# A change to a kernel

A Trainium2 kernel in raw Bass. Each change is traced through the code before it is run; then its result is given, and at the end why.

## The inputs

The reference program's inputs, by name, type and shape:

~~~text
x: float32 [64, 64, 128]
ctx_1024: float32 [64, 64, 128]
mask_BxS2_ik0: int32 [64, 64]
mask_BxS2_ik1: int32 [64, 64]
L0_attn_W_qkva: float32 [384, 128]
L0_attn_gamma: float32 [128]
L0_xattn_ln_l_w: float32 [128]
L0_xattn_ln_l_b: float32 [128]
L0_xattn_ln_c_w: float32 [128]
L0_xattn_ln_c_b: float32 [128]
L0_xattn_Wq: float32 [128, 1024]
L0_xattn_Wkv: float32 [128, 2048]
L0_xattn_Wo: float32 [1024, 128]
L0_xattn_bo: float32 [128]
L0_ffn_Wr: float32 [128, 8]
L0_ffn_W1: float32 [8, 128, 512]
L0_ffn_b1: float32 [8, 512]
L0_ffn_W2: float32 [8, 512, 128]
L0_ffn_b2: float32 [8, 128]
L1_attn_x_proj_mu: float32 [128]
L1_attn_xl_w1: float32 [32, 128]
L1_attn_xl_w2: float32 [160, 32]
L1_attn_xl_b2: float32 [160]
L1_attn_x_out_w: float32 [128, 160]
L1_attn_x_bias: float32 [5, 128]
L1_attn_r_w: float32 [64, 128]
L1_attn_w_w1: float32 [64, 128]
L1_attn_w_w2: float32 [64, 64]
L1_attn_w_b: float32 [64]
L1_attn_k_w: float32 [64, 128]
L1_attn_v_w: float32 [128, 128]
L1_attn_g_w: float32 [128, 128]
L1_attn_bonus: float32 [4, 16]
L1_attn_gn_weight: float32 [128]
L1_attn_gn_bias: float32 [128]
L1_attn_o_w: float32 [128, 128]
L1_xattn_igate_w: float32 [4, 384]
L1_xattn_igate_b: float32 [4]
L1_xattn_fgate_w: float32 [4, 384]
L1_xattn_fgate_b: float32 [4]
L1_xattn_out_w: float32 [128]
L1_ffn_weight: float32 [128, 128]
L2_attn_W_dkv: float32 [128, 32]
L2_attn_W_uk: float32 [32, 512]
L2_attn_W_uv: float32 [32, 512]
L2_attn_W_dq: float32 [128, 64]
L2_attn_W_uq: float32 [64, 512]
L2_attn_W_qr: float32 [64, 256]
L2_attn_W_kr: float32 [128, 32]
L2_attn_W_out: float32 [512, 128]
L2_attn_idx_wq: float32 [128, 256]
L2_attn_idx_wk: float32 [128, 64]
L2_attn_idx_w: float32 [4]
L2_attn_raw_delta: float32 [16]
L2_xattn_w_q: float32 [128, 128]
L2_xattn_w_kv: float32 [128, 256]
L2_xattn_w_proj: float32 [128, 128]
L2_xattn_b_proj: float32 [128]
L2_xattn_g_x: float32 [128]
L2_xattn_b_x: float32 [128]
L2_xattn_g_kv: float32 [128]
L2_xattn_b_kv: float32 [128]
L2_ffn_gate_w: float32 [8, 128]
L2_ffn_w1: float32 [8, 352, 128]
L2_ffn_w3: float32 [8, 352, 128]
L2_ffn_w2: float32 [8, 128, 352]
L3_attn_Wq: float32 [128, 128]
L3_attn_bq: float32 [128]
L3_attn_Wk: float32 [128, 128]
L3_attn_bk: float32 [128]
L3_attn_Wv: float32 [128, 128]
L3_attn_bv: float32 [128]
L3_attn_Wo: float32 [128, 128]
L3_attn_bo: float32 [128]
L3_xattn_Wq: float32 [128, 128]
L3_xattn_bq: float32 [128]
L3_xattn_Wk: float32 [128, 128]
L3_xattn_bk: float32 [128]
L3_xattn_Wv: float32 [128, 128]
L3_xattn_bv: float32 [128]
L3_ffn_W_experts: float32 [8, 128, 128]
L3_ffn_b_experts: float32 [8, 128]
L3_ffn_W_router: float32 [8, 128]
L3_ffn_b_router: float32 [8]
~~~

## The kernel

This version passes the check below. Parts that the changes do not touch are left out, as marked.

~~~python
from contextlib import ExitStack
import numpy as np
import concourse.bass as bass
from concourse import mybir
F32 = mybir.dt.float32
I32 = mybir.dt.int32
ALU = mybir.AluOpType
ACT = mybir.ActivationFunctionType
AX = mybir.AxisListType
B, T, D = 64, 64, 128
G = 512
NB = G // T
NT = G // 128
TURNS = B * T // (2 * G)
S = (0, 1)
# ... lines 16 to 18 left out
        self.sem, self.names, self.done = sem, list(names), 0
        self.number = {n: k for k, n in enumerate(self.names)}
        assert len(self.number) == len(self.names)
    def at(self, name, s):
        return 2 * self.number[name] + s + 1
    def one(self, name, s):
        assert self.done == 2 * self.number[name] + s, (name, s, self.names[self.done // 2], self.done % 2)
        self.done += 1
        return 1
# ... lines 28 to 36 left out
    at, n = {}, 0
    for name, w in table:
        at[name] = (n, w)
# ... lines 40 to 46 left out
def constants():
# ... lines 48 to 71 left out
    even = p[p % 2 == 0]
# ... lines 73 to 78 left out
class Core:
# ... lines 80 to 86 left out
        self.psum = [[ctx.enter_context(nc.psum_tensor(f"psum{s}{k}", [128, G], F32)) for k in range(4)] for s in S]
# ... lines 88 to 91 left out
    def const(self, name, rows=slice(0, 128)):
        o, w = CONST_AT[name]
        return self.c[rows, o:o + w]
    def weight(self, name, rows=slice(0, 128)):
        if name in self.moe_at:
            o, w = self.moe_at[name]
            return self.moe[rows, o:o + w]
        o, w = self.w_at[name]
        return self.w[rows, o:o + w]
    def steps(self, name, parts):
        sem = self.ctx.enter_context(self.nc.semaphore(name))
        self.sems.append(sem)
        return Steps(sem, many(*parts))
    def b(self, name, s, rows=slice(0, 128)):
        if name[0] == "t":
            return self.wide(s, int(name[1:]), 1, rows)
        return self.buf[name][s][rows, :]
    def wide(self, s, j, n, rows=slice(0, 128)):
        return self.buf["tmp"][s][rows, j * G:(j + n) * G]
# ... lines 111 to 114 left out
class Norm:
    PE, DVE, ACT = ("mean", "var"), ("xc", "h"), ("sq", "ln", "rstd")
    def __init__(self, core, sub, src="x", out="h"):
        self.k, self.sub, self.src, self.out = core, sub, src, out
# ... lines 119 to 223 left out
            eng.tensor_tensor_scan(k.b("t5", s), k.b("t4", s), k.psum[s][2][:], 0.0, ALU.mult, ALU.add)\
# ... lines 225 to 227 left out
            eng.tensor_tensor(k.b("t5", s), k.b("t5", s), k.psum[s][0][:], ALU.mult)\
# ... lines 229 to 251 left out
class TwiceNorm(Norm):
    PE = Norm.PE
    ACT = (*Norm.ACT, "r2", "ln2", "rstd2")
    DVE = (*Norm.DVE, "var2", "lat", "latb")
    def __init__(self, core, sub, w, b):
        super().__init__(core, sub)
        self.w, self.bias = w, b
# ... lines 259 to 288 left out
class L0Xattn(Sub):
# ... lines 290 to 306 left out
    def pe_program(self, eng):
        k, u = self.k, self
        self.norm.pe(eng)
        for hh in range(2):
# ... lines 311 to 330 left out
            for j in range(4 * hh, 4 * hh + 4):
# ... lines 332 to 340 left out
                for s in S:
# ... lines 342 to 345 left out
                    for h in range(8):
                        half = slice(64 * (h % 2), 64 * (h % 2) + 64)
# ... lines 348 to 400 left out
    def dve_program(self, eng):
# ... lines 402 to 406 left out
        for hh in range(2):
# ... lines 408 to 412 left out
            for j in range(4 * hh, 4 * hh + 4):
# ... lines 414 to 421 left out
                outs = lambda s, c: k.psum[s][2 + c][:, 0:260].rearrange("p (h c) -> p h c", c=65)
# ... lines 423 to 430 left out
                        eng.tensor_tensor(k.b("t14", s)[:, c * 256:(c + 1) * 256].rearrange("p (h c) -> p h c", c=64),
                                          outs(s, c)[:, :, 0:64],
                                          k.small[s][:, 4 * c:4 * c + 4].unsqueeze(2).broadcast_to([128, 4, 64]),
                                          ALU.mult).then_inc(u.dve.sem, u.dve.one(f"{name}{j}", s))
# ... lines 435 to 443 left out
class Gate:
    PE, ACT = ("logit",), ("gexp",)
    DVE = ("glogit", "gmax", "gsub", "gsum", "grecip", "gprob", "gm0", "ge0", "gkey0", "gmk0", "gsel0", "grest",
           "gm1", "ge1", "gkey1", "gmk1", "gsel1", "gboth", "gate")
    def __init__(self, core, sub, weight, bias=None):
        self.k, self.sub, self.weight, self.bias = core, sub, weight, bias
# ... lines 450 to 524 left out
class L0Ffn(Sub):
# ... lines 526 to 569 left out
            mm.then_inc(u.pe.sem, u.pe.one("fill", s))
# ... lines 571 to 575 left out
                        eng.wait_ge(u.act.sem, u.act.at("fill", s))
# ... lines 577 to 609 left out
    def act_program(self, eng):
# ... lines 611 to 613 left out
        for s in S:
            eng.wait_ge(u.pe.sem, u.pe.at("htok", s))
            eng.copy(k.b("t6", s), k.psum[s][0][:]).then_inc(u.act.sem, u.act.one("htok", s))
        for s in S:
            eng.wait_ge(u.pe.sem, u.pe.at("gt", s))
            eng.copy(k.b("t7", s, slice(0, 80)), k.psum[s][1][0:80, :]).then_inc(u.act.sem, u.act.one("gt", s))
        for s in S:
            eng.wait_ge(u.pe.sem, u.pe.at("fill", s))
            for b in range(2):
                to = self.places().rearrange("p (e s t b c) -> p e s t b c", e=8, s=2, t=NT, b=2)[:, :, s, :, b, :]
                ins = eng.copy(to, k.psum[s][2 + b][:, 0:320].rearrange("p (t e c) -> p e t c", t=NT, e=8))
            ins.then_inc(u.act.sem, u.act.one("fill", s))
        for j in range(self.E // 2):
            for odd in range(2):
                e = 2 * j + odd
                eng.wait_ge(u.pe.sem, u.pe.at(f"up{j}", odd))
                for c in range(self.HID):
                    ins = eng.activation(self.hidden(odd)[:, c * 160:(c + 1) * 160],
                                         k.psum[odd][c // 3][:, c % 3 * 160:(c % 3 + 1) * 160], ACT.Relu,
                                         bias=k.weight("l0f_b1")[:, e * 4 + c:e * 4 + c + 1])
                ins.then_inc(u.act.sem, u.act.one(f"relu{j}", odd))
# ... lines 635 to 639 left out
    def dve_program(self, eng):
# ... lines 641 to 656 left out
            eng.tensor_tensor(hot("t5", s), hot("t4", s), over(self.gate.g(s, 1)), ALU.mult)\
               .then_inc(u.dve.sem, u.dve.one("gated", s))
        for j in range(self.E // 2):
            for odd in range(2):
                e = 2 * j + odd
                eng.wait_ge(u.pe.sem, u.pe.at(f"down{j}", odd))
                eng.tensor_scalar(self.results().rearrange("p (b e c) -> p b e c", e=8, c=10)[:, :, e, :],
                                  k.psum[odd][2][:, 0:160].rearrange("p (b c) -> p b c", c=10),
                                  k.weight("l0f_b2")[:, e:e + 1], None, ALU.add).then_inc(u.dve.sem, u.dve.one(f"y{j}", odd))
# ... lines 666 to 668 left out
class GroupNorm:
    PE, ACT, DVE = ("gmean", "gvar"), ("gsq", "gln", "grstd"), ("gxc", "gn")
    def __init__(self, core, sub, src, ready):
        self.k, self.sub, self.src, self.ready = core, sub, src, ready
# ... lines 673 to 682 left out
    def act(self, eng):
        k, u = self.k, self.sub
        for s in S:
            eng.wait_ge(u.dve.sem, u.dve.at("gxc", s))
            eng.activation(k.b("t13", s), k.b("t12", s), ACT.Square).then_inc(u.act.sem, u.act.one("gsq", s))
# ... lines 688 to 691 left out
        for s in S:
            eng.wait_ge(u.act.sem, u.act.at("gln", s))
            eng.activation(k.b("t13", s), k.b("t13", s), ACT.Exp, scale=-0.5).then_inc(u.act.sem, u.act.one("grstd", s))
# ... lines 695 to 705 left out
class L1Xattn(Sub):
    def __init__(self, core, prev):
# ... lines 708 to 713 left out
        self.gn = GroupNorm(core, self, "t11", lambda eng, s: eng.wait_ge(self.dve.sem, self.dve.at("out", s)))
    def pe_program(self, eng):
        k, u = self.k, self
        self.norm.pe(eng)
        for bank, name in ((0, "ig"), (1, "fg")):
# ... lines 719 to 726 left out
        for s in S:
            eng.wait_ge(u.dve.sem, u.dve.at("m", s))
            for h, t, b in place:
# ... lines 730 to 732 left out
                eng.matmul(out, k.b("t5", s, rows)[:, at:at + T], k.const("row32", rows), start=True, stop=False,
                           tile_position=pos)
                mm = eng.matmul(out, k.const("negrow32", rows), k.b("t6", s, rows)[:, at:at + T], start=False, stop=True,
                                tile_position=pos)
            mm.then_inc(u.pe.sem, u.pe.one("logd", s))
        for s in S:
            for h, t, b in place:
                rows, at = slice(32 * h, 32 * h + 32), t * 128 + b * T
                mm = eng.matmul(k.psum[s][h][b * T:(b + 1) * T, 256 + t * T:256 + (t + 1) * T],
                                k.b("c", s, rows)[:, at:at + T], k.b("h", s, rows)[:, at:at + T], start=True, stop=True,
                                tile_position=(32 * h, 64 * b))
            mm.then_inc(u.pe.sem, u.pe.one("qk", s))
        for s in S:
            eng.wait_ge(u.dve.sem, u.dve.at("c", s))
            eng.wait_ge(k.ctok_in[s], 16)
            for h, t, b in place:
                rows, cols = slice(64 * b, 64 * b + 64), slice((h * NT + t) * T, (h * NT + t + 1) * T)
                weights = k.wide(s, 8, 2, rows)[:, cols]
                heads = slice(32 * h, 32 * h + 32)
# ... lines 752 to 757 left out
    def act_program(self, eng):
# ... lines 759 to 763 left out
        for s in S:
            eng.wait_ge(u.act.sem, u.act.at("fabs", s))
            eng.activation(k.b("t3", s), k.b("t3", s), ACT.Exp, scale=-1.0).then_inc(u.act.sem, u.act.one("fexp", s))
        for s in S:
            eng.wait_ge(u.act.sem, u.act.at("fexp", s))
            eng.activation(k.b("t3", s), k.b("t3", s), ACT.Ln, bias=1.0).then_inc(u.act.sem, u.act.one("fln", s))
        for s in S:
            eng.wait_ge(u.dve.sem, u.dve.at("csm", s))
            eng.activation(k.b("t7", s), k.b("t7", s), ACT.Exp, scale=-1.0).then_inc(u.act.sem, u.act.one("expnm", s))
        for s in S:
            eng.wait_ge(u.dve.sem, u.dve.at("dmin", s))
            eng.activation(k.wide(s, 8, 2), k.wide(s, 8, 2), ACT.Exp).then_inc(u.act.sem, u.act.one("dexp", s))
# ... lines 776 to 782 left out
    def dve_program(self, eng):
# ... lines 784 to 798 left out
            eng.tensor_scalar(k.b("t5", s), k.psum[s][0][:], k.weight("l1x_igb"), None, ALU.add)\
# ... lines 800 to 834 left out
        for s in S:
            eng.wait_ge(u.dve.sem, u.dve.at("norme", s))
            eng.reciprocal(k.b("t10", s), k.b("t10", s)).then_inc(u.dve.sem, u.dve.one("nrec", s))
        for s in S:
            eng.wait_ge(u.dve.sem, u.dve.at("nrec", s))
            tile = lambda name, b: k.b(name, s).rearrange("p (t b q) -> p t b q", b=2, q=T)[:, :, b, :]
            for b in range(2):
                ins = eng.tensor_tensor(tile("t11", b), k.psum[s][b][:, 0:256].rearrange("p (t q) -> p t q", q=T),
# ... lines 843 to 849 left out
class L3Xattn(Sub):
    def __init__(self, core, prev):
        super().__init__(core, prev)
        self.pe = core.steps("l3x_pe", [*Norm.PE, "k", "v", "q", "score", "turn", "pv"])
        self.act = core.steps("l3x_act", [*Norm.ACT, "ks", "vs", "exp", "probs"])
        self.dve = core.steps("l3x_dve", ["fill", "fillneg", *Norm.DVE, "qs", "masked", "max", "sub", "sum", "recip", "scaled", "x"])
        self.norm = Norm(core, self)
    def pe_program(self, eng):
# ... lines 858 to 875 left out
        for s in S:
            eng.wait_ge(u.act.sem, u.act.at("ks", s))
            eng.wait_ge(u.dve.sem, u.dve.at("qs", s))
            for t in range(NT):
                for b in range(2):
                    at = t * 128 + b * T
                    mm = eng.matmul(k.psum[s][2][b * T:(b + 1) * T, t * T:(t + 1) * T], k.b("t5", s)[:, at:at + T],
                                    k.b("t6", s)[:, at:at + T], start=True, stop=True)
            mm.then_inc(u.pe.sem, u.pe.one("score", s))
        for s in S:
            eng.wait_ge(u.dve.sem, u.dve.at("scaled", s))
            for tp in range(2):
                mm = eng.transpose(k.psum[s][0][:, tp * 128:(tp + 1) * 128], k.b("t11", s)[:, tp * 128:(tp + 1) * 128],
                                   k.const("ident"))
            mm.then_inc(u.pe.sem, u.pe.one("turn", s))
        for s in S:
            eng.wait_ge(u.act.sem, u.act.at("probs", s))
            eng.wait_ge(u.act.sem, u.act.at("vs", s))
# ... lines 894 to 900 left out
            mm.then_inc(u.pe.sem, u.pe.one("pv", s))
    def act_program(self, eng):
        k, u = self.k, self
        self.norm.act(eng)
        for s in S:
            eng.wait_ge(u.pe.sem, u.pe.at("k", s))
            eng.activation(k.b("t6", s), k.psum[s][2][:], ACT.Identity, bias=k.weight("l3x_bk"))\
               .then_inc(u.act.sem, u.act.one("ks", s))
        for s in S:
            eng.wait_ge(u.pe.sem, u.pe.at("v", s))
            eng.copy(k.b("t7", s), k.psum[s][3][:]).then_inc(u.act.sem, u.act.one("vs", s))
        for s in S:
            eng.wait_ge(u.dve.sem, u.dve.at("sub", s))
            eng.activation(k.b("t11", s)[:, 0:256], k.b("t11", s)[:, 0:256], ACT.Exp).then_inc(u.act.sem, u.act.one("exp", s))
        for s in S:
            eng.wait_ge(u.pe.sem, u.pe.at("turn", s))
            eng.copy(k.b("t12", s)[:, 0:256], k.psum[s][0][:, 0:256]).then_inc(u.act.sem, u.act.one("probs", s))
    def dve_program(self, eng):
        k, u = self.k, self
        for s in S:
            eng.wait_ge(k.mask_in[s], 80)
            eng.tensor_scalar(k.fill1[s][:], k.fill1[s][:].bitcast(I32), 0.0, 1.0, ALU.not_equal, ALU.subtract)\
               .then_inc(u.dve.sem, u.dve.one("fill", s))
        for s in S:
            eng.wait_ge(u.dve.sem, u.dve.at("fill", s))
            eng.tensor_scalar(k.fill1[s][:], k.fill1[s][:], 3e38, None, ALU.mult).then_inc(u.dve.sem, u.dve.one("fillneg", s))
        self.norm.dve(eng)
        for s in S:
            eng.wait_ge(u.pe.sem, u.pe.at("q", s))
            eng.tensor_scalar(k.b("t5", s), k.psum[s][0][:], k.weight("l3x_bq"), None, ALU.add)\
               .then_inc(u.dve.sem, u.dve.one("qs", s))
        w = lambda s: k.b("t11", s)[:, 0:256]
        tiles = lambda s: w(s).rearrange("p (t j) -> p t j", j=T)
        for s in S:
            eng.wait_ge(u.pe.sem, u.pe.at("score", s))
            eng.wait_ge(u.dve.sem, u.dve.at("fillneg", s))
            eng.scalar_tensor_tensor(w(s), k.psum[s][2][:, 0:256], 128 ** -0.5, k.fill1[s][:], ALU.mult, ALU.add)\
               .then_inc(u.dve.sem, u.dve.one("masked", s))
        for s in S:
            eng.wait_ge(u.dve.sem, u.dve.at("masked", s))
            eng.tensor_reduce(k.small[s][:, 0:4], tiles(s), AX.X, ALU.max).then_inc(u.dve.sem, u.dve.one("max", s))
        for s in S:
            eng.wait_ge(u.dve.sem, u.dve.at("max", s))
            eng.tensor_tensor(tiles(s), tiles(s), k.small[s][:, 0:4].unsqueeze(2).broadcast_to([128, 4, T]), ALU.subtract)\
               .then_inc(u.dve.sem, u.dve.one("sub", s))
        for s in S:
            eng.wait_ge(u.act.sem, u.act.at("exp", s))
            eng.tensor_reduce(k.small[s][:, 4:8], tiles(s), AX.X, ALU.add).then_inc(u.dve.sem, u.dve.one("sum", s))
        for s in S:
            eng.wait_ge(u.dve.sem, u.dve.at("sum", s))
            eng.reciprocal(k.small[s][:, 8:12], k.small[s][:, 4:8]).then_inc(u.dve.sem, u.dve.one("recip", s))
        for s in S:
            eng.wait_ge(u.dve.sem, u.dve.at("recip", s))
            eng.tensor_tensor(tiles(s), tiles(s), k.small[s][:, 8:12].unsqueeze(2).broadcast_to([128, 4, T]), ALU.mult)\
               .then_inc(u.dve.sem, u.dve.one("scaled", s))
        for s in S:
            eng.wait_ge(u.pe.sem, u.pe.at("pv", s))
            for t2 in range(2):
                to = k.b("x", s).rearrange("p (a t n) -> p a t n", t=2, n=128)[:, :, t2, :]
                ins = eng.scalar_tensor_tensor(to, k.psum[s][1 + t2][:, 0:256].rearrange("p (a n) -> p a n", n=128),
                                               k.weight("l3x_bv"), to, ALU.add, ALU.add)
            ins.then_inc(u.dve.sem, u.dve.one("x", s))
class Attention16:
# ... lines 964 to 1058 stand in the diff
            keys_ready(eng, s)
            eng.tensor_tensor(k.wide(s, 7, 4).rearrange("p (b h j) -> p b h j", h=4, j=T),
# ... lines 1061 to 1098 stand in the diff
               .then_inc(u.dve.sem, u.dve.one("x", s))
class L2Xattn(Sub):
    def __init__(self, core, prev):
# ... lines 1102 to 1108 stand in the diff
        k, u = self.k, self
        self.norm.pe(eng)
        for s in S:
            eng.wait_ge(u.dve.sem, u.dve.at("latb", s))
            eng.matmul(k.psum[s][0][:], k.weight("l2x_wq"), k.b("t3", s), start=True, stop=True)\
               .then_inc(u.pe.sem, u.pe.one("q", s))
        for s in S:
            eng.wait_ge(u.dve.sem, u.dve.at("kvn", s))
            eng.matmul(k.psum[s][2][:], k.weight("l2x_wkv")[:, 0:D], k.b("t4", s), start=True, stop=True)\
               .then_inc(u.pe.sem, u.pe.one("k", s))
        for s in S:
            eng.wait_ge(u.act.sem, u.act.at("qs", s))
        self.att.pe(eng)
    def act_program(self, eng):
        k, u = self.k, self
        self.norm.act(eng)
        for s in S:
            eng.wait_ge(u.pe.sem, u.pe.at("q", s))
            eng.copy(k.b("t5", s), k.psum[s][0][:]).then_inc(u.act.sem, u.act.one("qs", s))
        self.att.act(eng)
    def dve_program(self, eng):
        k, u = self.k, self
        for s in S:
            eng.wait_ge(k.mask_in[s], 80)
            eng.tensor_scalar(k.fill0[s][:], k.fill0[s][:].bitcast(I32), 0.0, 1.0, ALU.not_equal, ALU.subtract)\
               .then_inc(u.dve.sem, u.dve.one("fill", s))
        for s in S:
            eng.wait_ge(u.dve.sem, u.dve.at("fill", s))
            eng.tensor_scalar(k.fill0[s][:], k.fill0[s][:], 1e9, None, ALU.mult)\
               .then_inc(u.dve.sem, u.dve.one("fillneg", s))
        for s in S:
            eng.tensor_scalar(k.keymask[s][:], k.keymask[s][:].bitcast(I32), 0.0, None, ALU.not_equal)\
               .then_inc(u.dve.sem, u.dve.one("keymask", s))
        self.norm.dve(eng)
        for s in S:
            eng.tensor_scalar(k.b("t4", s), k.b("cn", s), k.weight("l2x_gkv"), k.weight("l2x_bkv"),
                              ALU.mult, ALU.add).then_inc(u.dve.sem, u.dve.one("kvn", s))
        for s in S:
            eng.wait_ge(u.pe.sem, u.pe.at("k", s))
            eng.wait_ge(u.dve.sem, u.dve.at("keymask", s))
            eng.tensor_tensor(k.b("t6", s), k.psum[s][2][:], k.keymask[s][:], ALU.mult)\
               .then_inc(u.dve.sem, u.dve.one("ks", s))
        self.att.dve(eng, lambda eng, s: eng.wait_ge(u.dve.sem, u.dve.at("ks", s)))
class L3Attn(Sub):
    def __init__(self, core, prev):
# ... lines 1154 to 1160 stand in the diff
        k, u = self.k, self
        self.norm.pe(eng)
        for bank, name, w in ((0, "q", k.weight("l3a_wq")), (1, "qr", k.rotated[:, 0:D]), (2, "k", k.weight("l3a_wk")),
                              (3, "kr", k.rotated[:, D:2 * D])):
            for s in S:
                if name == "q":
                    eng.wait_ge(u.dve.sem, u.dve.at("h", s))
                eng.matmul(k.psum[s][bank][:], w, k.b("h", s), start=True, stop=True)\
                   .then_inc(u.pe.sem, u.pe.one(name, s))
        self.att.pe(eng)
    def act_program(self, eng):
        self.norm.act(eng)
        self.att.act(eng)
    def dve_program(self, eng):
        k, u = self.k, self
        self.norm.dve(eng)
        over = lambda table: k.const(table).unsqueeze(1).broadcast_to([128, NB, T])
        for bank, a, out, part, bias, rbias in ((0, "q", "t5", "t4", "l3a_bq", 0), (2, "k", "t6", "t7", "l3a_bk", 1)):
            for s in S:
                eng.wait_ge(u.pe.sem, u.pe.at(a, s))
                eng.scalar_tensor_tensor(per_batch(k.b(out, s)), per_batch(k.psum[s][bank][:]), k.weight(bias),
                                         over("rcos"), ALU.add, ALU.mult).then_inc(u.dve.sem, u.dve.one(a + "c", s))
            for s in S:
                eng.wait_ge(u.pe.sem, u.pe.at(a + "r", s))
                eng.scalar_tensor_tensor(per_batch(k.b(part, s)), per_batch(k.psum[s][bank + 1][:]),
                                         k.rot_bias[:, rbias:rbias + 1], over("rsin"), ALU.add, ALU.mult)\
                   .then_inc(u.dve.sem, u.dve.one(a + "s", s))
            for s in S:
                eng.wait_ge(u.dve.sem, u.dve.at(a + "s", s))
                eng.tensor_tensor(k.b(out, s), k.b(out, s), k.b(part, s), ALU.add)\
                   .then_inc(u.dve.sem, u.dve.one(a + "rope", s))
        self.att.dve(eng, lambda eng, s: eng.wait_ge(u.dve.sem, u.dve.at("krope", s)))
class L2Attn(Sub):
    ROPE = ["q0", "q1", "q2", "q3", "k", "ks"]
    def __init__(self, core, prev):
        super().__init__(core, prev)
        rope = self.ROPE
        pe = [*Norm.PE, "ckv", "cq"] + ["r_" + n for n in rope] + [f"{a}{p}" for p in range(4) for a in "qk"]
        act = [*Norm.ACT, "ckv", "cq"] + [f"{a}_{n}" for n in rope for a in ("abs", "exp", "ln")] + [f"q{p}" for p in range(4)]
        dve = [*Norm.DVE] + [n for r in rope for n in (f"mu_{r}", f"rot_{r}")] + ["kr"] + [f"k{p}" for p in range(4)]
        for t in range(4):
            pe += [f"v{t}_0", f"v{t}_1", f"score{t}", f"turn{t}", f"pv{t}", f"back{t}"]
            act += [f"v{t}_0", f"exp{t}", f"probs{t}", f"outs{t}"]
            dve += [f"v{t}_1", f"max{t}", f"sub{t}", f"recip{t}", f"out{t}"]
        self.pe = core.steps("l2a_pe", pe + ["wo"])
        self.act = core.steps("l2a_act", act)
        self.dve = core.steps("l2a_dve", dve + ["x"])
        self.norm = Norm(core, self)
    QR = ("t0", "t1", "t13", "t14")
    def pe_program(self, eng):
# ... lines 1211 to 1220 left out
        for j, n in enumerate(self.ROPE):
# ... lines 1222 to 1246 left out
        for t in range(4):
            for b in range(2):
                for s in S:
# ... lines 1250 to 1252 left out
                    elif b == 0:
                        eng.wait_ge(u.act.sem, u.act.at(f"outs{t - 1}", s))
# ... lines 1255 to 1257 left out
                    for h2 in range(2):
                        mm = eng.matmul(k.psum[s][1 + 2 * b][64 * h2:64 * h2 + 64, :], ckv(s)[:, at:at + T],
                                        k.weight("l2a_uv", slice(0, 32)), start=True, stop=True)
                    mm.then_inc(u.pe.sem, u.pe.one(f"v{t}_{b}", s))
            for s in S:
# ... lines 1263 to 1266 left out
                for h in range(8):
                    half = slice(64 * (h % 2), 64 * (h % 2) + 64)
                    for b in range(2):
                        at = t * 128 + b * T
                        out = k.psum[s][2 * (h % 2)][b * T:(b + 1) * T, h // 2 * T:(h // 2 + 1) * T]
                        eng.matmul(out, k.b(f"t{5 + h // 2}", s, half)[:, at:at + T],
                                   k.b(f"t{9 + h // 2}", s, half)[:, at:at + T], start=True, stop=False)
                        mm = eng.matmul(out, k.b(self.QR[h // 2], s, half)[:, at:at + T],
                                        k.b("t4", s, half)[:, at:at + T], start=False, stop=True)
                mm.then_inc(u.pe.sem, u.pe.one(f"score{t}", s))
            for s in S:
                eng.wait_ge(u.act.sem, u.act.at(f"exp{t}", s))
                for p in range(4):
                    mm = eng.transpose(k.psum[s][1][:, p * 128:(p + 1) * 128],
                                       k.b("t15", s)[:, p * 128:(p + 1) * 128], k.const("ident"))
                mm.then_inc(u.pe.sem, u.pe.one(f"turn{t}", s))
            for s in S:
                eng.wait_ge(u.act.sem, u.act.at(f"probs{t}", s))
                eng.wait_ge(u.dve.sem, u.dve.at(f"v{t}_1", s))
                for h in range(8):
                    half = slice(64 * (h % 2), 64 * (h % 2) + 64)
# ... lines 1288 to 1292 left out
                mm.then_inc(u.pe.sem, u.pe.one(f"pv{t}", s))
            for s in S:
# ... lines 1295 to 1298 left out
                mm.then_inc(u.pe.sem, u.pe.one(f"back{t}", s))
        for s in S:
# ... lines 1301 to 1304 left out
            mm.then_inc(u.pe.sem, u.pe.one("wo", s))
    def act_program(self, eng):
        k, u = self.k, self
        self.norm.act(eng)
        for s in S:
            eng.wait_ge(u.pe.sem, u.pe.at("ckv", s))
            eng.copy(k.b("t2", s, slice(0, 32)), k.psum[s][2][0:32, :]).then_inc(u.act.sem, u.act.one("ckv", s))
        for s in S:
            eng.wait_ge(u.pe.sem, u.pe.at("cq", s))
            eng.copy(k.b("t3", s, slice(0, 64)), k.psum[s][3][0:64, :]).then_inc(u.act.sem, u.act.one("cq", s))
        for j, n in enumerate(self.ROPE):
# ... lines 1316 to 1320 left out
            for s in S:
                eng.wait_ge(u.act.sem, u.act.at("abs_" + n, s))
                eng.activation(k.b(part, s), k.b(part, s), ACT.Exp, scale=-1.0).then_inc(u.act.sem, u.act.one("exp_" + n, s))
            for s in S:
                eng.wait_ge(u.act.sem, u.act.at("exp_" + n, s))
                eng.activation(k.b(part, s), k.b(part, s), ACT.Ln, bias=1.0).then_inc(u.act.sem, u.act.one("ln_" + n, s))
        for p in range(4):
            for s in S:
                eng.wait_ge(u.pe.sem, u.pe.at(f"q{p}", s))
                eng.wait_ge(u.dve.sem, u.dve.at("kr", s))
                eng.copy(k.b(f"t{5 + p}", s), k.psum[s][p % 2][:]).then_inc(u.act.sem, u.act.one(f"q{p}", s))
        for t in range(4):
# ... lines 1333 to 1336 left out
            for s in S:
                eng.wait_ge(u.dve.sem, u.dve.at(f"sub{t}", s))
                eng.activation(k.b("t15", s), k.b("t15", s), ACT.Exp, scale=96 ** -0.5)\
                   .then_inc(u.act.sem, u.act.one(f"exp{t}", s))
            for s in S:
                eng.wait_ge(u.pe.sem, u.pe.at(f"turn{t}", s))
                eng.copy(k.b("t3", s), k.psum[s][1][:]).then_inc(u.act.sem, u.act.one(f"probs{t}", s))
            for s in S:
                eng.wait_ge(u.pe.sem, u.pe.at(f"back{t}", s))
                eng.copy(k.wide(s, 5, 4).rearrange("p (q n) -> p q n", n=G)[:, :, t * 128:(t + 1) * 128],
                         k.psum[s][1][:].rearrange("p (q n) -> p q n", n=128)).then_inc(u.act.sem, u.act.one(f"outs{t}", s))
    def dve_program(self, eng):
# ... lines 1349 to 1362 left out
        for s in S:
            eng.wait_ge(u.dve.sem, u.dve.at("rot_ks", s))
            eng.tensor_tensor(k.b("t4", s), k.b("t15", s), k.b("t5", s), ALU.add).then_inc(u.dve.sem, u.dve.one("kr", s))
# ... lines 1366 to 1369 left out
        for t in range(4):
# ... lines 1371 to 1375 left out
            heads = lambda bank: bank[:, 0:256].rearrange("p (q j) -> p q j", j=T)
            sm = lambda s, c: k.small[s][:, 0:16].rearrange("p (a q o) -> p a q o", a=2, o=2)[:, :, :, c]
            mine = lambda s, c: k.b("t15", s).rearrange("p (q o j) -> p q o j", o=2, j=T)[:, :, c, :]
            for s in S:
                eng.wait_ge(u.pe.sem, u.pe.at(f"score{t}", s))
# ... lines 1381 to 1383 left out
            for s in S:
                eng.wait_ge(u.dve.sem, u.dve.at(f"max{t}", s))
                if t:
                    eng.wait_ge(u.pe.sem, u.pe.at(f"back{t - 1}", s))
# ... lines 1388 to 1390 left out
                ins.then_inc(u.dve.sem, u.dve.one(f"sub{t}", s))
            outs = lambda s, c: k.psum[s][2 + c][:, 0:260].rearrange("p (q c) -> p q c", c=65)
            for s in S:
                eng.wait_ge(u.pe.sem, u.pe.at(f"pv{t}", s))
                for c in range(2):
                    ins = eng.reciprocal(sm(s, c)[:, 1], outs(s, c)[:, :, 64])
                ins.then_inc(u.dve.sem, u.dve.one(f"recip{t}", s))
            for s in S:
                eng.wait_ge(u.dve.sem, u.dve.at(f"recip{t}", s))
# ... lines 1400 to 1403 left out
        for s in S:
            eng.wait_ge(u.pe.sem, u.pe.at("wo", s))
            eng.tensor_tensor(k.b("x", s), k.psum[s][0][:], k.b("x", s), ALU.add).then_inc(u.dve.sem, u.dve.one("x", s))
class L1Attn(Sub):
# ... lines 1408 to 1446 left out
        for name, bank, w, x, ready in (("r", 2, "l1a_r", "t7", "in0"), ("ww1", 3, "l1a_ww1", "t8", "in1"),
                                        ("k", 1, "l1a_k", "t9", "in2"), ("ww2", 0, None, None, None),
                                        ("v", 2, "l1a_v", "t10", "in3"), ("g", 3, "l1a_g", "t11", "in4")):
# ... lines 1450 to 1489 left out
    def act_program(self, eng):
# ... lines 1491 to 1497 left out
        for s in S:
            eng.wait_ge(u.pe.sem, u.pe.at("x0", s))
            eng.activation(k.b("t5", s), k.psum[s][0][:], ACT.Tanh, bias=k.weight("l1a_b2")).then_inc(u.act.sem, u.act.one("x1", s))
        for s in S:
            eng.wait_ge(u.pe.sem, u.pe.at("x0e", s))
            eng.activation(k.b("t6", s, slice(0, 32)), k.psum[s][1][0:32, :], ACT.Tanh,
                           bias=k.weight("l1a_b2e", slice(0, 32))).then_inc(u.act.sem, u.act.one("x1e", s))
        for s in S:
            eng.wait_ge(u.pe.sem, u.pe.at("r", s))
            eng.copy(k.b("t3", s), k.psum[s][2][:]).then_inc(u.act.sem, u.act.one("r", s))
# ... lines 1508 to 1526 left out
            eng.activation(k.b("t11", s), k.psum[s][3][:], ACT.Silu).then_inc(u.act.sem, u.act.one("silu", s))
# ... lines 1528 to 1558 left out
            eng.wait_ge(u.act.sem, u.act.at("ks", s))
            eng.tensor_copy(late("t13", s), early("t9", s)).then_inc(u.dve.sem, u.dve.one("ksh", s))
        for s in S:
            eng.scalar_tensor_tensor(k.b("t14", s), k.b("t3", s), k.weight("l1a_bonus"), k.b("t9", s), ALU.mult, ALU.mult)\
# ... lines 1563 to 1565 left out
            eng.tensor_copy(late("t15", s), early("t10", s)).then_inc(u.dve.sem, u.dve.one("xv", s))
        for s in S:
            eng.wait_ge(u.pe.sem, u.pe.at("bonus", s))
            eng.wait_ge(u.act.sem, u.act.at("vs", s))
            eng.tensor_tensor(k.b("t14", s), k.b("t8", s), k.psum[s][0][:], ALU.mult).then_inc(u.dve.sem, u.dve.one("bv", s))
# ... lines 1571 to 1576 left out
                eng.tensor_tensor(k.b(w, s), k.b("t13", s), k.psum[s][j % 2][:], ALU.mult).then_inc(u.dve.sem, u.dve.one(f"kv{j}", s))
# ... lines 1578 to 1795 left out
def small(k, ctx):
# ... lines 1797 to 1799 left out
    k.vbd = [t(f"vbd{s}", 2 * 8 * 18) for s in S]
    k.fill0 = [t(f"fill0_{s}", 256) for s in S]
# ... lines 1802 to 1809 left out
    k.small = [t(f"small{s}", 64) for s in S]
    k.keymask = [t(f"keymask{s}", G) for s in S]
# ... lines 1812 to 1825 left out
def setup_vector(k, eng, pe, dve, act):
# ... lines 1827 to 1852 left out
        rows, part = slice(32 * g, 32 * g + 32), 1 + g % 2
# ... lines 1854 to 1859 left out
        for h2 in range(2):
# ... lines 1861 to 1864 left out
    for odd in range(2):
        for h in range(4):
            to = k.vexp[:].rearrange("p (v r) -> p v r", v=16)[:, :, odd * 64 + h * 16:odd * 64 + h * 16 + 16]
# ... lines 1868 to 1871 left out
def pad(a, rows=128):
# ... lines 1873 to 1877 left out
def weight_layouts(i):
# ... lines 1879 to 1897 left out
    wide = lambda w: np.repeat(w.reshape(4, 3, 128).transpose(2, 1, 0), 32, axis=2).reshape(128, 384)
# ... lines 1899 to 1933 left out
        sem = lambda n: ctx.enter_context(nc.semaphore(n))
# ... lines 1935 to 2033 left out
    at, n = zip(*[columns([(name, a.shape[1]) for name, a in p]) for p in packs])
# ... lines 2035 to 2051 left out
~~~

## The check

Each version is built for the chip and then run in the instruction-level simulator with its race detector on. The run must end, and the outputs must be finite and agree with the reference within bounds. A version can fail by a data race, a semaphore race, a deadlock, NaN or inf, wrong values, a read of memory that it has not written, or a refusal by the build. The simulator fills memory that was never written with NaN and refuses most reads of bytes that still belong to an earlier tile.

## Change 1, to the kernel above

~~~diff
--- before.py
+++ after.py
@@ -964,95 +964,178 @@
     def __init__(self, core, sub, masked, scale, values, value_w, value_bias, out_w, out_bias):
         self.k, self.sub, self.masked, self.scale = core, sub, masked, scale
         self.values, self.value_w, self.value_bias, self.out_w, self.out_bias = values, value_w, value_bias, out_w, out_bias
-    PE = [n for j in range(8) for n in ([f"v{j}"] if j % 2 == 0 else []) + [f"score{j}", f"turn{j}", f"pv{j}"]
-          + ([f"back{j}"] if j % 2 else [])] + ["wo"]
-    ACT = [n for j in range(8) for n in ([f"vs{j}"] if j % 2 == 0 else []) + [f"exp{j}", f"probs{j}"]
-           + ([f"outs{j}"] if j % 2 else [])]
-    DVE = ["spread"] + [n for j in range(8) for n in (f"fill{j}", f"max{j}", f"sub{j}", f"recip{j}", f"out{j}")] + ["x"]
+    PE = ["v0", "even0", "odd0"] + [
+        n for j in range(8)
+        for n in ([f"even{j + 1}", f"odd{j + 1}"] if j < 7 else []) + ([f"back{j - 1}"] if j in (2, 4, 6) else [])
+        + ([f"v{j + 1}"] if j in (1, 3, 5) else []) + [f"turn{j}", f"pv{j}"]] + ["back7", "wo"]
+    ACT = ["vs0", "exp0"] + [
+        n for j in range(8)
+        for n in [f"probs{j}"] + ([f"outs{j - 1}"] if j in (2, 4, 6) else []) + ([f"exp{j + 1}"] if j < 7 else [])
+        + ([f"vs{j + 1}"] if j in (1, 3, 5) else [])] + ["outs7"]
+    @staticmethod
+    def dve_steps(masked):
+        soft = lambda j: ([f"fill{j}"] if masked else []) + [f"max{j}", f"sub{j}"]
+        return ["spread"] + soft(0) + [n for j in range(8) for n in ([f"recip{j - 1}", f"out{j - 1}"] if j else [])
+                                       + (soft(j + 1) if j < 7 else [])] + ["recip7", "out7", "x"]
+    def exps(self, s, j):
+        return self.k.b("t15" if j % 2 else "t11", s)
+    def pe_scores(self, eng, j):
+        k, u = self.k, self.sub
+        t, half = j // 2, j % 2
+        for odd, name in enumerate(("even", "odd")):
+            g = 2 * half + odd
+            rows = slice(32 * g, 32 * g + 32)
+            for s in S:
+                if odd:
+                    eng.wait_ge(u.pe.sem, u.pe.at(f"even{j}", s))
+                elif j:
+                    eng.wait_ge(u.dve.sem, u.dve.at(f"fill{j - 1}" if self.masked else f"sub{j - 1}", s))
+                for b in range(2):
+                    at = t * 128 + b * T
+                    mm = eng.matmul(k.psum[s][0][b * T:(b + 1) * T, odd * 256:odd * 256 + 256], k.b("t5", s, rows)[:, at:at + T],
+                                    k.wide(s, 7, 4, rows)[:, (2 * t + b) * 256:(2 * t + b + 1) * 256],
+                                    start=True, stop=True, tile_position=(32 * g, 64 * b))
+                mm.then_inc(u.pe.sem, u.pe.one(f"{name}{j}", s))
+    def pe_values(self, eng, j):
+        k, u = self.k, self.sub
+        vw = k.weight(self.value_w[0])[:, self.value_w[1]:self.value_w[1] + D]
+        for s in S:
+            if j >= 4:
+                eng.wait_ge(u.act.sem, u.act.at(f"outs{j - 3}", s))
+            elif j:
+                eng.wait_ge(u.act.sem, u.act.at("vs0", s))
+            else:
+                eng.wait_ge(u.dve.sem, u.dve.at("spread", s))
+            for b in range(2):
+                at = (j // 2) * 128 + b * T
+                for h2 in range(2):
+                    mm = eng.matmul(k.psum[s][3][64 * h2:64 * h2 + 64, b * 128:(b + 1) * 128],
+                                    k.b(self.values, s)[:, at:at + T], vw, start=True, stop=True)
+            mm.then_inc(u.pe.sem, u.pe.one(f"v{j}", s))
+    def pe_back(self, eng, j):
+        k, u = self.k, self.sub
+        for s in S:
+            eng.wait_ge(u.dve.sem, u.dve.at(f"out{j}", s))
+            eng.wait_ge(u.act.sem, u.act.at(f"vs{j - 1}", s))
+            eng.transpose(k.psum[s][3][:, 0:128], k.b("t13", s)[:, 0:128], k.const("ident"))\
+               .then_inc(u.pe.sem, u.pe.one(f"back{j}", s))
     def pe(self, eng):
         k, u = self.k, self.sub
-        vw = k.weight(self.value_w[0])[:, self.value_w[1]:self.value_w[1] + D]
+        self.pe_values(eng, 0)
+        self.pe_scores(eng, 0)
         for j in range(8):
-            t, half = j // 2, j % 2
-            if half == 0:
-                for s in S:
-                    if j >= 2:
-                        eng.wait_ge(u.act.sem, u.act.at(f"probs{j - 1}", s))
-                        eng.wait_ge(u.pe.sem, u.pe.at(f"pv{j - 1}", s))
-                    else:
-                        eng.wait_ge(u.dve.sem, u.dve.at("spread", s))
-                    for b in range(2):
-                        at = t * 128 + b * T
-                        for h2 in range(2):
-                            mm = eng.matmul(k.psum[s][1][64 * h2:64 * h2 + 64, b * 128:(b + 1) * 128],
-                                            k.b(self.values, s)[:, at:at + T], vw, start=True, stop=True)
-                    mm.then_inc(u.pe.sem, u.pe.one(f"v{j}", s))
-            for s in S:
-                eng.wait_ge(u.dve.sem, u.dve.at(f"sub{j - 1}" if j else "spread", s))
-                if half == 0 and j:
-                    eng.wait_ge(u.act.sem, u.act.at(f"outs{j - 1}", s))
-                for g in (2 * half, 2 * half + 1):
-                    rows = slice(32 * g, 32 * g + 32)
-                    for b in range(2):
-                        at = t * 128 + b * T
-                        mm = eng.matmul(k.psum[s][2 * (g % 2)][b * T:(b + 1) * T, 0:256], k.b("t5", s, rows)[:, at:at + T],
-                                        k.wide(s, 7, 4, rows)[:, (2 * t + b) * 256:(2 * t + b + 1) * 256],
-                                        start=True, stop=True, tile_position=(32 * g, 64 * b))
-                mm.then_inc(u.pe.sem, u.pe.one(f"score{j}", s))
+            half = j % 2
+            if j < 7:
+                self.pe_scores(eng, j + 1)
+            if j in (2, 4, 6):
+                self.pe_back(eng, j - 1)
+            if j in (1, 3, 5):
+                self.pe_values(eng, j + 1)
             for s in S:
                 eng.wait_ge(u.act.sem, u.act.at(f"exp{j}", s))
                 for p in range(4):
                     mm = eng.transpose(k.psum[s][1][:, p * 128:(p + 1) * 128],
-                                       k.b("t11", s)[:, p * 128:(p + 1) * 128], k.const("ident"))
+                                       self.exps(s, j)[:, p * 128:(p + 1) * 128], k.const("ident"))
                 mm.then_inc(u.pe.sem, u.pe.one(f"turn{j}", s))
             for s in S:
                 eng.wait_ge(u.act.sem, u.act.at(f"probs{j}", s))
-                if half == 0 and j:
+                if j:
                     eng.wait_ge(u.dve.sem, u.dve.at(f"out{j - 1}", s))
                 vbd = k.vbd[s].ap().rearrange("p (b q c) -> p b q c", b=2, c=18)
                 for p in range(4):
                     for b in range(2):
-                        mm = eng.matmul(k.psum[s][3][b * T:(b + 1) * T, half * 72 + p * 18:half * 72 + (p + 1) * 18],
+                        mm = eng.matmul(k.psum[s][2][b * T:(b + 1) * T, half * 72 + p * 18:half * 72 + (p + 1) * 18],
                                         k.b("t12", s)[:, p * 128 + b * T:p * 128 + (b + 1) * T],
                                         vbd[:, b, 4 * half + p, :], start=True, stop=True)
                 mm.then_inc(u.pe.sem, u.pe.one(f"pv{j}", s))
-            if half:
-                for s in S:
-                    eng.wait_ge(u.dve.sem, u.dve.at(f"out{j}", s))
-                    eng.transpose(k.psum[s][0][:, 0:128], k.b("t13", s)[:, 0:128], k.const("ident"))\
-                       .then_inc(u.pe.sem, u.pe.one(f"back{j}", s))
+        self.pe_back(eng, 7)
         for s in S:
             eng.wait_ge(u.act.sem, u.act.at("outs7", s))
             eng.matmul(k.psum[s][1][:], k.weight(self.out_w), k.b("t14", s), start=True, stop=True)\
                .then_inc(u.pe.sem, u.pe.one("wo", s))
+    def act_exp(self, eng, j):
+        k, u = self.k, self.sub
+        for s in S:
+            eng.wait_ge(u.dve.sem, u.dve.at(f"sub{j}", s))
+            eng.activation(self.exps(s, j), self.exps(s, j), ACT.Exp, scale=1.0 if self.masked else self.scale)\
+               .then_inc(u.act.sem, u.act.one(f"exp{j}", s))
+    def act_values(self, eng, j):
+        k, u = self.k, self.sub
+        for s in S:
+            eng.wait_ge(u.pe.sem, u.pe.at(f"v{j}", s))
+            if j:
+                eng.wait_ge(u.pe.sem, u.pe.at(f"pv{j - 1}", s))
+            for h2 in range(2):
+                rows = slice(64 * h2, 64 * h2 + 64)
+                ins = eng.copy(k.vbd[s][rows, :].rearrange("p (q c) -> p q c", c=18)[:, :, 9 * h2:9 * h2 + 8],
+                               k.psum[s][3][rows, 0:256].rearrange("p (q c) -> p q c", c=16)[:, :, 8 * h2:8 * h2 + 8])
+            ins.then_inc(u.act.sem, u.act.one(f"vs{j}", s))
+    def act_outs(self, eng, j):
+        k, u = self.k, self.sub
+        for s in S:
+            eng.wait_ge(u.pe.sem, u.pe.at(f"back{j}", s))
+            to = k.b("t14", s)[:, (j // 2) * 128:(j // 2 + 1) * 128]
+            if self.value_bias:
+                ins = eng.activation(to, k.psum[s][3][:, 0:128], ACT.Identity, bias=k.weight(self.value_bias))
+            else:
+                ins = eng.copy(to, k.psum[s][3][:, 0:128])
+            ins.then_inc(u.act.sem, u.act.one(f"outs{j}", s))
     def act(self, eng):
         k, u = self.k, self.sub
+        self.act_values(eng, 0)
+        self.act_exp(eng, 0)
         for j in range(8):
-            t, half = j // 2, j % 2
-            if half == 0:
-                for s in S:
-                    eng.wait_ge(u.pe.sem, u.pe.at(f"v{j}", s))
-                    for h2 in range(2):
-                        rows = slice(64 * h2, 64 * h2 + 64)
-                        ins = eng.copy(k.vbd[s][rows, :].rearrange("p (q c) -> p q c", c=18)[:, :, 9 * h2:9 * h2 + 8],
-                                       k.psum[s][1][rows, 0:256].rearrange("p (q c) -> p q c", c=16)[:, :, 8 * h2:8 * h2 + 8])
-                    ins.then_inc(u.act.sem, u.act.one(f"vs{j}", s))
-            for s in S:
-                eng.wait_ge(u.dve.sem, u.dve.at(f"sub{j}", s))
-                eng.activation(k.b("t11", s), k.b("t11", s), ACT.Exp, scale=1.0 if self.masked else self.scale)\
-                   .then_inc(u.act.sem, u.act.one(f"exp{j}", s))
             for s in S:
                 eng.wait_ge(u.pe.sem, u.pe.at(f"turn{j}", s))
                 eng.copy(k.b("t12", s), k.psum[s][1][:]).then_inc(u.act.sem, u.act.one(f"probs{j}", s))
-            if half:
-                for s in S:
-                    eng.wait_ge(u.pe.sem, u.pe.at(f"back{j}", s))
-                    to = k.b("t14", s)[:, t * 128:(t + 1) * 128]
-                    if self.value_bias:
-                        ins = eng.activation(to, k.psum[s][0][:, 0:128], ACT.Identity, bias=k.weight(self.value_bias))
-                    else:
-                        ins = eng.copy(to, k.psum[s][0][:, 0:128])
-                    ins.then_inc(u.act.sem, u.act.one(f"outs{j}", s))
+            if j in (2, 4, 6):
+                self.act_outs(eng, j - 1)
+            if j < 7:
+                self.act_exp(eng, j + 1)
+            if j in (1, 3, 5):
+                self.act_values(eng, j + 1)
+        self.act_outs(eng, 7)
+    def dve_softmax(self, eng, j):
+        k, u = self.k, self.sub
+        heads = lambda ap: ap.rearrange("p (h j) -> p h j", j=T)
+        if self.masked:
+            for s in S:
+                eng.wait_ge(u.pe.sem, u.pe.at(f"odd{j}", s))
+                if j >= 2:
+                    eng.wait_ge(u.pe.sem, u.pe.at(f"turn{j - 2}", s))
+                eng.scalar_tensor_tensor(
+                    heads(self.exps(s, j)), heads(k.psum[s][0][:]), self.scale,
+                    k.fill0[s][:, (j // 2) * T:(j // 2 + 1) * T].unsqueeze(1).broadcast_to([128, 8, T]), ALU.mult, ALU.add)\
+                   .then_inc(u.dve.sem, u.dve.one(f"fill{j}", s))
+        scores = lambda s: self.exps(s, j) if self.masked else k.psum[s][0][:]
+        for s in S:
+            if self.masked:
+                eng.wait_ge(u.dve.sem, u.dve.at(f"fill{j}", s))
+            else:
+                eng.wait_ge(u.pe.sem, u.pe.at(f"odd{j}", s))
+                if j:
+                    eng.wait_ge(u.dve.sem, u.dve.at(f"sub{j - 1}", s))
+            eng.tensor_reduce(k.small[s][:, 0:8], heads(scores(s)), AX.X, ALU.max)\
+               .then_inc(u.dve.sem, u.dve.one(f"max{j}", s))
+        for s in S:
+            eng.wait_ge(u.dve.sem, u.dve.at(f"max{j}", s))
+            if j >= 2:
+                eng.wait_ge(u.pe.sem, u.pe.at(f"turn{j - 2}", s))
+            eng.tensor_tensor(heads(self.exps(s, j)), heads(scores(s)),
+                              k.small[s][:, 0:8].unsqueeze(2).broadcast_to([128, 8, T]), ALU.subtract)\
+               .then_inc(u.dve.sem, u.dve.one(f"sub{j}", s))
+    def dve_outputs(self, eng, j):
+        k, u = self.k, self.sub
+        half = j % 2
+        outs = lambda s: k.psum[s][2][:, half * 72:half * 72 + 72].rearrange("p (h c) -> p h c", c=9)
+        for s in S:
+            eng.wait_ge(u.pe.sem, u.pe.at(f"pv{j}", s))
+            eng.reciprocal(k.small[s][:, 8:16], outs(s)[:, :, 8]).then_inc(u.dve.sem, u.dve.one(f"recip{j}", s))
+        for s in S:
+            eng.wait_ge(u.dve.sem, u.dve.at(f"recip{j}", s))
+            eng.tensor_tensor(k.b("t13", s)[:, half * T:half * T + T].rearrange("p (h c) -> p h c", c=8),
+                              outs(s)[:, :, 0:8], k.small[s][:, 8:16].unsqueeze(2).broadcast_to([128, 8, 8]), ALU.mult)\
+               .then_inc(u.dve.sem, u.dve.one(f"out{j}", s))
     def dve(self, eng, keys_ready):
         k, u = self.k, self.sub
         for s in S:
@@ -1061,38 +1144,13 @@
                               per_batch(k.b("t6", s)).unsqueeze(2).broadcast_to([128, NB, 4, T]),
                               k.const("head4").unsqueeze(1).unsqueeze(3).broadcast_to([128, NB, 4, T]), ALU.mult)\
                .then_inc(u.dve.sem, u.dve.one("spread", s))
-        heads = lambda ap: ap.rearrange("p (h j) -> p h j", j=T)
+        self.dve_softmax(eng, 0)
         for j in range(8):
-            t, half = j // 2, j % 2
-            for s in S:
-                eng.wait_ge(u.pe.sem, u.pe.at(f"score{j}", s))
-                if self.masked:
-                    for c in range(2):
-                        ins = eng.scalar_tensor_tensor(
-                            heads(k.b("t11", s)[:, c * 256:(c + 1) * 256]), heads(k.psum[s][2 * c][:, 0:256]), self.scale,
-                            k.fill0[s][:, t * T:(t + 1) * T].unsqueeze(1).broadcast_to([128, 4, T]), ALU.mult, ALU.add)
-                else:
-                    for c in range(2):
-                        ins = eng.tensor_copy(k.b("t11", s)[:, c * 256:(c + 1) * 256], k.psum[s][2 * c][:, 0:256])
-                ins.then_inc(u.dve.sem, u.dve.one(f"fill{j}", s))
-            for s in S:
-                eng.wait_ge(u.dve.sem, u.dve.at(f"fill{j}", s))
-                eng.tensor_reduce(k.small[s][:, 0:8], heads(k.b("t11", s)), AX.X, ALU.max)\
-                   .then_inc(u.dve.sem, u.dve.one(f"max{j}", s))
-            for s in S:
-                eng.wait_ge(u.dve.sem, u.dve.at(f"max{j}", s))
-                eng.tensor_tensor(heads(k.b("t11", s)), heads(k.b("t11", s)),
-                                  k.small[s][:, 0:8].unsqueeze(2).broadcast_to([128, 8, T]), ALU.subtract)\
-                   .then_inc(u.dve.sem, u.dve.one(f"sub{j}", s))
-            outs = lambda s: k.psum[s][3][:, half * 72:half * 72 + 72].rearrange("p (h c) -> p h c", c=9)
-            for s in S:
-                eng.wait_ge(u.pe.sem, u.pe.at(f"pv{j}", s))
-                eng.reciprocal(k.small[s][:, 8:16], outs(s)[:, :, 8]).then_inc(u.dve.sem, u.dve.one(f"recip{j}", s))
-            for s in S:
-                eng.wait_ge(u.dve.sem, u.dve.at(f"recip{j}", s))
-                eng.tensor_tensor(k.b("t13", s)[:, half * T:half * T + T].rearrange("p (h c) -> p h c", c=8),
-                                  outs(s)[:, :, 0:8], k.small[s][:, 8:16].unsqueeze(2).broadcast_to([128, 8, 8]), ALU.mult)\
-                   .then_inc(u.dve.sem, u.dve.one(f"out{j}", s))
+            if j:
+                self.dve_outputs(eng, j - 1)
+            if j < 7:
+                self.dve_softmax(eng, j + 1)
+        self.dve_outputs(eng, 7)
         for s in S:
             eng.wait_ge(u.pe.sem, u.pe.at("wo", s))
             eng.scalar_tensor_tensor(k.b("x", s), k.psum[s][1][:], k.weight(self.out_bias), k.b("x", s), ALU.add, ALU.add)\
@@ -1102,7 +1160,7 @@
         super().__init__(core, prev)
         self.pe = core.steps("l2x_pe", [*TwiceNorm.PE, "q", "k", *Attention16.PE])
         self.act = core.steps("l2x_act", [*TwiceNorm.ACT, "qs", *Attention16.ACT])
-        self.dve = core.steps("l2x_dve", ["fill", "fillneg", "keymask", *TwiceNorm.DVE, "kvn", "ks", *Attention16.DVE])
+        self.dve = core.steps("l2x_dve", ["fill", "fillneg", "keymask", *TwiceNorm.DVE, "kvn", "ks", *Attention16.dve_steps(True)])
         self.norm = TwiceNorm(core, self, "l2x_gx", "l2x_bx")
         self.att = Attention16(core, self, True, 8 ** -0.5, "t4", ("l2x_wkv", D), None, "l2x_wo", "l2x_bo")
     def pe_program(self, eng):
@@ -1154,7 +1212,7 @@
         super().__init__(core, prev)
         self.pe = core.steps("l3a_pe", [*Norm.PE, "q", "qr", "k", "kr", *Attention16.PE])
         self.act = core.steps("l3a_act", [*Norm.ACT, *Attention16.ACT])
-        self.dve = core.steps("l3a_dve", [*Norm.DVE, "qc", "qs", "qrope", "kc", "ks", "krope", *Attention16.DVE])
+        self.dve = core.steps("l3a_dve", [*Norm.DVE, "qc", "qs", "qrope", "kc", "ks", "krope", *Attention16.dve_steps(False)])
         self.norm = Norm(core, self)
         self.att = Attention16(core, self, False, 8 ** -0.5, "h", ("l3a_wv", 0), "l3a_bv", "l3a_wo", "l3a_bo")
     def pe_program(self, eng):
~~~

### Trace

1. The diff, hunk by hunk.
 - Step lists: `score{j}` becomes `even{j}`/`odd{j}`; PE, ACT and DVE lists are reordered for a pipeline; `dve_steps(masked)` drops `fill` when unmasked.
 - `exps`: t11 for even j, t15 for odd j.
 - `pe_scores`: all scores go to bank 0, columns 0:256 (even) and 256:512 (odd).
 - `pe_values`: v moves from bank 1 to bank 3, columns 0:256. `pe_back`: back moves from bank 0 to bank 3, columns 0:128.
 - `pe`: loop j issues scores j+1, back j-1 (j=2,4,6), v j+1 (j=1,3,5), turn j in bank 1, pv j in bank 2 (was 3).
 - ACT: `act_exp`, `act_values` (reads bank 3, writes vbd), `act_outs` (reads bank 3, writes t14), and a new loop.
 - DVE: `dve_softmax`, `dve_outputs`; the unmasked form reads bank 0 directly.
 - L2Xattn and L3Attn take `dve_steps(True)` and `dve_steps(False)`.

2. Step order against `one()`. PE issues v0, even0, odd0, then in j=0: even1, odd1, turn0, pv0; j=1: even2, odd2, v2, turn1, pv1; j=2: even3, odd3, back1, turn2, pv2. The list gives the same, and ends in back7, wo. ACT issues vs0, exp0, probs0, exp1, probs1, exp2, vs2, probs2, outs1, exp3; the list agrees. DVE issues spread, soft0, soft1, recip0, out0, soft2, and at the end recip7, out7, x; the list agrees. Each stage does s=0 then s=1, so no assertion fires.

3. Do even and odd scores collide in bank 0? They use row tiles 32g for g=2*half and 2*half+1, and the Trainium skill's PSUM page warns that different row tiles must not write one bank at once. `eng.wait_ge(u.pe.sem, u.pe.at(f"even{j}", s))` stands before the odd matmuls. The next even waits `fill{j-1}` (masked) or `sub{j-1}`, each behind odd j-1 and the last DVE read of the bank. For j=0, `pe_values(eng, 0)` has already waited `spread` for both s. In L2X the q read is covered by the caller's wait on `qs`; in L3A the DVE reads of q, qr, k and kr precede `spread` in the count. Bank 0 closes.

4. Are t11 and t15 overwritten early? The write for j≥2 waits `turn{j - 2}`, whose transposes are the last readers of that buffer; `exp{j-2}` comes before that turn. The first writes, j=0 and j=1, write the buffers before exp reads them. Columns `small[0:8]`: masked max j follows fill j, counted after sub j-1; unmasked max waits sub j-1 explicitly. Only one PSUM tensor input is given to each VectorE instruction, so the operands are legal.

5. Bank 1, t12 and bank 2. turn j follows pv j-1, which waited `probs{j - 1}`, so the copy out of bank 1 is done, and matmuls complete in order on this engine. ACT overwrites t12 only after turn j, which follows pv j-1, the reader. pv j waits `out{j - 1}`, so VectorE has left bank 2; recip j waits pv j, hence out j-1 has also left `small[8:16]`. t13: out2 is behind pv2, which stands after back1 on PE. vbd: vs2 waits `pv1`, and pv2 waits probs2, counted after vs2. These close.

6. Can the engines wait in a circle? v2 waits vs0, done early. turn1 waits exp1; pv1 waits probs1 and out0; vs2 then needs exp2 (sub2, odd2) and pv1. back1 needs out1, which needs pv1. v4 waits outs1, which waits back1, issued in the trip before. pv6 and back7 follow likewise. No cycle appears.

7. Bank 3, shared by v and back. The issue order on PE is v0, v2 (trip 1), back1 (trip 2), v4 (trip 3), back3 (trip 4), v6 (trip 5), back5 (trip 6), back7. Each must follow the ACT read of its predecessor.
 - v2 over v0: `u.act.at("vs0", s)` covers it.
 - v4 over back1: `outs{j - 3}` = outs1. v6 over back3: outs3. Both cover.
 - back1 over v2: is the read by vs2 finished? `pe_back(eng, j - 1)` at j=2 calls with argument 1, and the wait is `u.act.at(f"vs{j - 1}", s)` = vs0. That is the read of v0, not of v2.
 - back3 over v4 waits vs2, while vs4 is the reader. back5 over v6 waits vs4, while vs6 is the reader. back7 waits vs6, its first correct case besides the earlier outs5, which precedes vs6? ACT trip 6 runs probs6, outs5, exp7, so outs5 comes after vs6 of trip 5.

8. Correction and extension to step 7: back7 follows back5, whose reader is outs5 in ACT trip 6, after vs6, so the vs6 wait alone does not cover it. back7 also waits out7, behind pv7, which waits probs7, counted after outs5 on ACT. That case closes.

9. Does some other chain order vs2 before back1? Before back1, PE has waited on ACT for vs0, exp0, probs0, exp1 and probs1. In the ACT count, probs1 precedes exp2 and vs2, so reaching probs1 says nothing of vs2. On DVE, PE waited at most out1 and fill2 or sub2. out1 comes from pv1 through recip1; fill2, max2 and sub2 come from odd2 and turn0. No `dve_softmax` or `dve_outputs` line waits on the ACT semaphore. Thus no path runs from vs2 to back1.
 In the other direction, vs2 waits v2 and pv1, both before back1, so back1 is not ordered before vs2 either. vs2 copies `k.psum[s][3][rows, 0:256]`; back1 transposes into `k.psum[s][3][:, 0:128]`. The columns 0:128 overlap on all partitions, a read and a write from ACT and PE with nothing between them. The same holds for back3 with vs4 and back5 with vs6, in both layers and for both s.

10. Could it still come out right by timing? After pv1, ACT has exp2 of a 512-column tile for both s, possibly already under way, then vs2; DVE has recip1 and out1 before back1. Neither side is held by the other, so either may come first, and even a lucky order remains unordered. The PSUM page states that semaphores must guard a bank by bank and quadrant, and that PE writing while ACT reads is a collision.

11. Weighing. Step lists, bank 0, the t11/t15 double buffer and the wait graph close. The missing order of vs2 before back1 is independent of schedule as an absent edge, and a race detector should meet it in the first Attention16 that runs. Wrong values would be a possible consequence behind it. Forecast: a data race on PSUM bank 3.

Verdict before the run: it fails with a data race (chance of passing: 3 in 100).

### Result

The version failed with a data race.

~~~text
PsumBankConflict: PSUM bank conflict (core 0): PE WRITE(psum03) and the earlier Activation READ(psum03) both use PSUM bank 3, partitions 0-31, and nothing orders them: the earlier instruction is Activation instruction #330 and engine PE is only synchronized with Activation instructions through #327.
Prior Instruction I-4473 : ACT TensorCopy wait:S[l2x_pe]>=31 out=[dt.float32@vbd0_set:[[288, 64], [18, 16], [1, 8]]] in=[dt.float32@psum03_set:[[512, 64], [16, 16], [1, 8]]] 
Current Instruction I-2545 :  PE Matmult wait:S[l2x_act]>=15 out=[dt.float32@psum03_set:[[512, 128], [1, 128]]] in=[dt.float32@consts_set:[[2549, 128], [1, 128]], dt.float32@tmp0_set+6656:[[8192, 128], [1, 128]]] start_tensor_calc=True stop_tensor_calc=True is_transpose=True tile_size=(128, 128) tile_position=(0, 0)  update:S[l2x_pe]++1
~~~

## Trying a fix

Step 7 found it, step 9 its missing path. `S[l2x_act]>=15` on PE I-2545, `back1`, is `vs0`; ACT I-4473 waits `S[l2x_pe]>=31`, which is `pv1`, so it is `vs2`, whose count is 27. The repair must wait for each back's preceding bank 3 reader.

~~~diff
--- before.py
+++ after.py
@@ -1017,5 +1017,5 @@
         for s in S:
             eng.wait_ge(u.dve.sem, u.dve.at(f"out{j}", s))
-            eng.wait_ge(u.act.sem, u.act.at(f"vs{j - 1}", s))
+            eng.wait_ge(u.act.sem, u.act.at(f"vs{j + 1}" if j < 7 else "outs5", s))
             eng.transpose(k.psum[s][3][:, 0:128], k.b("t13", s)[:, 0:128], k.const("ident"))\
                .then_inc(u.pe.sem, u.pe.one(f"back{j}", s))
~~~

The patched line puts back1, back3 and back5 behind vs2, vs4 and vs6, and back7 behind outs5, in both layers. The new risk is a circle: vs2 needs exp2, v2 and pv1, whose PE work all precedes back1, and the later rounds match. No step name or count changes. A hidden fault remains possible in left-out users of t15 or of the banks, or in the unmasked layer, which runs only after this point. Chance of passing: 88 in 100.

The patched version passed the check.

The run confirms that the named order was missing and that no circle or second fault follows in the simulator; the patched version was not run on a chip. The patch cures the fault. For back7 it states an order that already held through out7. `turn2` now also stands behind vs2, which gives up that overlap. That the unmasked layer "runs only after this point" is a guess at left-out lines. No other printed place needs mending.

## Why change 1 failed

The rule is the Trainium skill's PSUM page: TensorE writing while ScalarE reads one bank and quadrant raises `PSUM_COLLISION`, so each write has to be ordered after the other engine's last read, by its own wait or through a chain of waits. Before the change, values used bank 1, where each turn waited `exp{j}`, counted after the latest `vs` step, and back used bank 0. On a chip the error could be raised, and the copy could read wrong data, whenever the accesses overlap; if the back lands first, the copy reads the back's output in columns 0:128 instead of the values.

The trace in hindsight. Steps 7 and 9 decided it and hold: the first found the wrong index, the second closed the other paths. Step 8 properly corrected the end of step 7: back7 is covered through out7, pv7 and probs7. The failing run settles the back1 case in L2X for s=0. The same gap for back3 and back5, and in L3Attn, follows from the code but was not shown by that failure; the patched version's wait covers each of them.

To carry over. When a change moves two producers into one PSUM bank, list that bank's writes in issue order and check that each write is ordered, by its own wait or through a chain of waits, after the other engine's last read of the bank that comes before it, recomputing the index in the semaphore name.
